# A change to a kernel

A Trainium2 kernel in raw Bass. Each change is traced through the code before it is run; then its result is given, and at the end why.

## The inputs

From the reference program:

~~~python
kernel_name = 'mk_prb_d2_jaxref_r8_587b2d'
~~~

The reference program's inputs, by name, type and shape:

~~~text
L0_attn_query: float32 [4, 1024, 128]
L0_attn_key: float32 [4, 256, 128]
L0_attn_value: float32 [4, 256, 128]
L0_attn_in_proj_weight: float32 [384, 128]
L0_attn_out_proj_weight: float32 [128, 128]
L0_ffn_w_gate: float32 [352, 128]
L0_ffn_w_up: float32 [352, 128]
L0_ffn_w_down: float32 [128, 352]
L1_attn_Wq: float32 [128, 128]
L1_attn_Wk: float32 [128, 128]
L1_attn_Wv: float32 [128, 128]
L1_attn_Wo: float32 [128, 128]
L1_attn_bo: float32 [128]
L1_attn_Wconv: float32 [128, 128, 3]
L1_ffn_gate_w: float32 [128, 8]
L1_ffn_bias: float32 [8]
L1_ffn_up_w: float32 [8, 128, 512]
L1_ffn_up_b: float32 [8, 512]
L1_ffn_down_w: float32 [8, 512, 128]
L1_ffn_down_b: float32 [8, 128]
L1_ffn_sw_up: float32 [128, 512]
L1_ffn_sb_up: float32 [512]
L1_ffn_sw_down: float32 [512, 128]
L1_ffn_sb_down: float32 [128]
~~~

## The kernel

This version passes the check below. Parts that the changes do not touch are left out, as marked.

~~~python
from contextlib import ExitStack
import concourse.bass as bass
from concourse import mybir
ALU = mybir.AluOpType
ACT = mybir.ActivationFunctionType
F32 = mybir.dt.float32
BF16 = mybir.dt.bfloat16
F32R = mybir.dt.float32r
I32 = mybir.dt.int32
U32 = mybir.dt.uint32
AX = mybir.AxisListType
P = 128
B, T, E = 4, 1024, 128
H, D = 16, 8
TILES = B * T // P
CHUNK = 512
CHUNKS = B * T // CHUNK
CT = CHUNK // P
INNER = 352
FPB = 16
STRIDE = 3
KEYS1 = 1 + (T - STRIDE) // STRIDE + 1
EXPERTS, HID = 8, 512
HT = HID // P
GH = 4
GROUPS = H // GH
PARTS = 3
PROWS = 6 * D
KROWS = 2 * PROWS
VW = 32
EPS = 1e-5
LOW0 = -1e30
LOW1 = -1e9
EXPONENT = 0x7F800000
MAGIC = 1.5 * 2.0 ** 22
START = 1
TUNING = [(8, 2800, 600, 1500, 1000), (10, 2800, 600, 2400, 1000)]
FIXED = 48
COUNTS = {
    "project": """
        xn_ready xq_steps xn_turned xnt_copied q_projected k_projected v_projected xq_turned xqt_copied
        qk_copied heads_done rests_done middles_done tails_done v_copied
        q_stored0 q_stored1 k_stored0 k_stored1""",
    "ffn": """
# ... lines 45 to 51 stand in the diff
        conv_copied k_projected k_copied v_projected v_copied k_stored router_steps sigmoid_done
        conv_split""",
    "experts": """
        x_split o_staged w_staged up_done gelu_done heads_act heads_dve tails_done down_done
        wt_turned wt_copied wide_done wide_copied sums_read adds_done y_turned o_turned ot_copied projected
        x_added res_steps res_ready out_stored""",
}
COUNTS["attention0"] = COUNTS["attention1"] = COUNTS.pop("attention")
EXPERT_ORDER = [EXPERTS] + list(range(EXPERTS))
BIAS_ROWS = 96
RAW = 3
CUTS = [(which, i) for i in range(EXPERTS + 1) for which in ("up", "down")]
def weight_source(io, which, i):
    e = EXPERT_ORDER[i]
    if which == "up":
        return io["up_w"][:, e, :] if e < EXPERTS else io["sw_up"]
    return (io["down_w"][:, e, :, :] if e < EXPERTS else io["sw_down"]).rearrange("p h e -> p (h e)")
def prime(sp, semaphores):
    for semaphore in semaphores.values():
        sp.sem_inc(semaphore, START)
def wait_apart(eng, semaphore, value, passed):
    eng.wait_ge(semaphore, value)
    eng.sem_inc(passed, 1)
def fp4_scales(eng, x, amax, scale, inverse, step, base):
    eng.tensor_reduce(amax, x, AX.X, ALU.max, apply_absolute_value=True).then_inc(step, 1)
    eng.wait_ge(step, base + 1)
    eng.tensor_scalar(scale, amax, 1.0 / 6.0, 1e-12, ALU.mult, ALU.max).then_inc(step, 1)
# ... lines 79 to 83 left out
def fp4_round(eng, x, v, m, scale, inverse, out, step, base, out_free=None):
    blocks = x.shape[1]
    wide = [x.shape[0], blocks, FPB]
# ... lines 87 to 99 left out
def prepare_weights(nc, io, sb):
    with ExitStack() as ctx:
        def tmp(name, shape, dt=F32):
            return ctx.enter_context(nc.sbuf_tensor(name, shape, dt))
        def sem(name):
            return ctx.enter_context(nc.semaphore(name))
# ... lines 106 to 116 left out
        built, shaped, w_step, w_turned, w_copied = (
            sem("built"), sem("shaped"), sem("w_step"), sem("w_turned"), sem("w_copied"))
# ... lines 119 to 124 left out
        def _(sp):
            for counts in sb["counts"].values():
                prime(sp, counts)
            x_view = io["x"].rearrange("b (g p) e -> p (b g) e", p=P)
            for b in range(B):
                tiles = slice(b * T // P, (b + 1) * T // P)
                sp.dma_start(sb["x"][:, tiles, :], x_view[:, tiles, :]).then_inc(x_in[b], 16)
            sp.wait_ge(w_zero, 1)
            for n, w in enumerate((io["w_gate"], io["w_up"])):
                for t in range(3):
                    rows = min(P, INNER - t * P)
                    sp.dma_start(flat[0:rows, (3 * n + t) * P:(3 * n + t + 1) * P],
                                 w[t * P:t * P + rows, :]).then_inc(w_in, 16)
            sp.dma_start(flat[:, 6 * P:6 * P + INNER], io["w_down"]).then_inc(w_in, 16)
            sp.dma_start(sb["wqkv"][:, :], io["wqkv"]).then_inc(qkv_in, 16)
            loads = [(sb["wout"][:, :], io["wout"]),
                     (sb["wq1"][:, :], io["wq1"]), (sb["wk1"][:, :], io["wk1"]), (sb["wv1"][:, :], io["wv1"]),
                     (sb["wo1"][:, :], io["wo1"]), (sb["wconv"][:, :, :], io["wconv"]),
                     (sb["gw"][:, :], io["gate_w"]), (sb["gbias"][:, :], io["gate_bias"]),
                     (sb["bo"][:, :], io["bo"]), (sb["upb"][:, 0:EXPERTS, :], io["up_b"]),
                     (sb["upb"][:, EXPERTS, :], io["sb_up"]), (sb["dnb"][0:BIAS_ROWS, :], io["down_b"])]
            for dst, src in loads:
                sp.dma_start(dst, src).then_inc(sb["later_in"], 16)
            for c in range(RAW):
                sp.dma_start(sb["raw"][c][:, :], weight_source(io, *CUTS[c])).then_inc(sb["raw_in"][c], 16)
            sb["later_loads"] = len(loads)
            sp.wait_ge(qkv_in, 16)
        @block.gpsimd
        def _(pool):
# ... lines 154 to 185 stand in the diff
            pool.wait_ge(moment_steps, 6)
            pool.tensor_scalar(var[:, :], var[:, :], 1.0, EPS, ALU.mult, ALU.add).then_inc(root_steps, 1)
            pool.wait_ge(root_steps, 1)
            pool.tensor_tensor(sb["rstd"][:, :], var[:, :], sb["minus_half"][:, 0:TILES], ALU.pow).then_inc(root_steps, 1)
        @block.vector
        def _(dve):
            dve.memset(flat, 0.0).then_inc(w_zero, 1)
            for g in range(TILES):
                if g % (T // P) == 0:
                    dve.wait_ge(x_in[g // (T // P)], 16)
                dve.bn_stats(stats[:, g, :], sb["x"][:, g, :]).then_inc(stats_done, 1)
            dve.wait_ge(stats_done, TILES)
            moments(dve, stats, sb["mean"][:, :], var[:, :], mtmp[:, :], moment_steps, 0)
            dve.wait_ge(w_in, 16 * 7)
            fp4_scales(dve, wn[:, :, :], wam[:, :], wsc[:, :], winv[:, :], w_step, 0)
            fp4_round(dve, wn[:, :, :], wv[:, :, :], wm[:, :, :], wsc[:, :], winv[:, :], wn[:, :, :],
                      w_step, 4).then_inc(w_step, 1)
        @block.tensor
        def _(pe):
            pe.wait_ge(shaped, 2)
            pe.wait_ge(w_step, 10)
            for n in range(2):
                for t in range(3):
                    last = pe.transpose(gt[n][:, t * P:(t + 1) * P], flat[:, (3 * n + t) * P:(3 * n + t + 1) * P],
                                        sb["ident"][:, :])
                last.then_inc(w_turned, 1)
# ... lines 212 to 248 left out
def store_parts(sp, where, rows, parts, first, count, stored):
    for row, part in enumerate(rows):
        dst = where[:, row, :, :, bass.ds(first, count)].rearrange("g d a t -> g (d a) t")
        sp.dma_start(dst, parts[:, part, :]).then_inc(stored, 16)
def load_operands(sp, sb, dram, layer, keys, b, g):
    loaded = sb["loaded"][layer][g]
    for odd in range(2):
        r0 = PROWS * odd
        for product, n in Q_ROW_PARTS:
            src = dram[f"q{layer}"][2 * g + odd, 0:n, :, :, bass.ds(b * T, T)].rearrange("n d a t -> (n d) a t")
            sp.dma_start(sb["qp"][g][r0 + product * D:r0 + (product + n) * D, odd:GH:2, 0:T], src).then_inc(loaded, 16)
        src = dram[f"k{layer}"][2 * g + odd, :, :, :, bass.ds(b * keys, keys)].rearrange("n d a t -> (n d) a t")
        sp.dma_start(sb["kp"][g][r0:r0 + PROWS, :, 0:keys], src).then_inc(loaded, 16)
def normalise_project(nc, sb, dram):
    with ExitStack() as ctx:
        def tmp(name, shape, dt=F32):
            return ctx.enter_context(nc.sbuf_tensor(name, shape, dt))
        def bank(name):
            return ctx.enter_context(nc.psum_tensor(name, [P, 512], F32))
# ... lines 268 to 275 left out
        parts.append([spare[:, i * PARTS * CHUNK:(i + 1) * PARTS * CHUNK].rearrange("p (r t) -> p r t", r=PARTS)
# ... lines 277 to 281 left out
        X = sb["x"]
# ... lines 283 to 296 left out
        def _(pool):
            with pool.Fori(0, CHUNKS // 2) as pair:
                for par in range(2):
                    n = 2 * pair + par
# ... lines 301 to 312 left out
        def _(sp):
            with sp.Fori(0, CHUNKS // 2) as pair:
                for par in range(2):
                    n = 2 * pair + par
                    for i, (where, rows, stored) in enumerate((("q0", range(PARTS), "q_stored"),
# ... lines 318 to 320 left out
                        store_parts(sp, dram[where], rows, parts[par][i], n * CHUNK, CHUNK,
# ... lines 322 to 325 left out
        def _(pe):
# ... lines 327 to 338 left out
            def project(n):
                pe.wait_ge(s["xnt_copied"], START + n + 1)
                for i, done in enumerate(("q_projected", "k_projected")):
# ... lines 342 to 357 left out
        def _(act):
# ... lines 359 to 366 left out
            def project(pair, par):
                n = 2 * pair + par
                for i, (done, stored, count, scale) in enumerate((("q_projected", "q_stored", Q_STORES, D ** -0.5),
# ... lines 370 to 373 left out
                    act.wait_ge(s[f"{stored}{par}"], START + count * pair)
# ... lines 375 to 387 left out
            with act.Fori(1, CHUNKS // 2) as pair:
                for par in range(2):
                    n = 2 * pair + par
                    copy_xn(n)
                    copy_xq(n - 1)
                    project(pair, par)
            copy_xq(CHUNKS - 1)
def quantised_ffn(nc, sb, dram):
    with ExitStack() as ctx:
        def tmp(name, shape, dt=F32):
            return ctx.enter_context(nc.sbuf_tensor(name, shape, dt))
        def bank(name):
            return ctx.enter_context(nc.psum_tensor(name, [P, 512], F32))
# ... lines 401 to 417 left out
        def _(sp):
# ... lines 419 to 421 left out
            for g in range(GROUPS):
                sp.wait_ge(s["operand_cleared"], START + g + 1)
                load_operands(sp, sb, dram, 0, T, 0, g)
        @block.gpsimd
        def _(pool):
            def stage(i):
                pool.wait_ge(s["gate_up_done"], START + 2 * i)
                pool.tensor_copy(xs[:, :], sb["big"][:, bass.ds(i * 2 * P, 2 * P)]).then_inc(s["x_staged"], 1)
            for g in range(GROUPS):
                stage(g)
                pool.memset(sb["qp"][g][0:KROWS, :, :], 0.0).then_inc(s["operand_cleared"], 1)
            with pool.Fori(GROUPS, PAIRS) as i:
                stage(i)
        @block.tensor
        def _(pe):
# ... lines 437 to 454 left out
            def down(i):
                pe.wait_ge(s["y_added"], START + i)
                for u in range(2):
                    pe.wait_ge(s["hqt_copied"], START + 4 * i + 2 * u + 2)
                    for k in range(3):
                        rows = min(P, INNER - k * P)
                        last = pe.matmul(p_down[:, u * P:(u + 1) * P], hqt[0:rows, u, k, :], sb["wd"][0:rows, k, :],
# ... lines 462 to 522 left out
class Geometry:
    def __init__(self, layer):
        self.layer = layer
        self.keys = T if layer == 0 else KEYS1
        self.key_tiles = -(-self.keys // P)
        self.fills, self.steps = [], []
        for qt in range(T // P):
            if layer == 0:
                lead, width = (CHUNK if qt >= CT else 0), P * (qt % CT + 1)
                if lead:
                    for j in range(GH):
                        self.fills.append(dict(heads=[j], qt=qt, k0=0, width=CHUNK, mask=None, partial=True))
                mask_w, mask_r = P, 0
            else:
                lead, width = 0, (P * qt + P - 1) // STRIDE + 1
                mask_w, mask_r = width - P * qt // STRIDE, P * qt % STRIDE
            per = 4 if width <= 128 else 2 if width <= 256 else 1
            for j in range(0, GH, per):
                self.fills.append(dict(heads=list(range(j, j + per)), qt=qt, k0=lead, width=width,
                                       mask=(mask_r, mask_w), partial=False))
        for c in range(T // CHUNK):
            last_key = (c + 1) * CHUNK - 1 if layer == 0 else ((c + 1) * CHUNK - 1) // STRIDE
            reach = P if layer == 0 else P * STRIDE
            for kt in range(last_key // P + 1):
                first_q = kt * reach - c * CHUNK
                off = max(0, first_q)
                end = min(CHUNK, first_q + reach)
                mask = (off - first_q, end - off) if end > off else None
# ... lines 551 to 560 stand in the diff
        if first:
            return ([("fill", 0, k, 0) for k in range(self.F)]
                    + [(what, 0, 0, 0) for what in ("tail", "turn_max", "copy_max")]
                    + [("fill", 1, k, 0) for k in range(self.lead)])
        out, now, starts = [], 0, []
        def put(cost, *entry):
            nonlocal now
            out.append((now, entry))
            now += cost
        def weigh(before, half):
            g, n = before
            st = self.steps[n]
            halves = self.halves(st)
            if half < len(halves):
                put(4 * (halves[half][1] - halves[half][0] + FIXED), "weigh", g, n, half)
                if st["last"] and half == len(halves) - 1:
                    put(0, "end", g, st["c"], 0)
                    out.append((now + self.out_time, ("turn_out", g, st["c"], 0)))
                    out.append((now + self.out_time + self.scale_time, ("scale_out", g, st["c"], 0)))
        before = None
        for g in range(GROUPS):
            starts.append(now)
            for n, st in enumerate(self.steps):
                for pair in range(2):
                    put(self.pair_cost(st), "pair", g, n, pair)
                    if before:
                        weigh(before, pair)
                before = (g, n)
            put(0, "next_load", g, 0, 0)
        starts.append(now)
        for half in range(2):
            weigh(before, half)
        length = now / GROUPS
        cost = [len(f["heads"]) * f["width"] + FIXED for f in self.fills]
        for g in range(1, GROUPS if last else GROUPS + 2):
            for k in range(self.F):
                if (g == 1 and k < self.lead) or (g == GROUPS + 1 and k >= self.lead):
                    continue
                at = starts[g - 1] + length * (sum(cost[:k]) - sum(cost[:self.lead])) / sum(cost)
                out.append((at, ("fill", g, k, 0)))
                if k == self.F - 1:
                    out.append((at + 1, ("tail", g, 0, 0)))
                    out.append((at + self.tail_time, ("turn_max", g, 0, 0)))
                    out.append((at + self.tail_time + self.copy_time, ("copy_max", g, 0, 0)))
# ... lines 605 to 614 stand in the diff
        def sem(name):
            return ctx.enter_context(nc.semaphore(f"a{layer}_{name}"))
        RING = 3
        probs = [tmp(f"probs{i}", [P, GH, CHUNK]) for i in range(RING)]
        tops = [tmp(f"tops{i}", [P, GH, T // P]) for i in range(2)]
        tops_lead = [tmp(f"tops_lead{i}", [P, GH, T // P - CT]) for i in range(2)]
        top_rest = tmp("top_rest", [P, GH, T // P])
        top_parts = tmp("top_parts", [P, PARTS, GH, T // P], BF16)
        top_rows = tmp("top_rows", [PARTS * GH * (T // P), P], BF16)
        o_raw = tmp("o_raw", [P, CHUNK])
        inv_sum = tmp("inv_sum", [P, CT, GH])
        p_s = [ctx.enter_context(nc.psum_tensor(f"a{layer}_ps{i}", [P, 512], F32)) for i in range(2)]
        p_st = [ctx.enter_context(nc.psum_tensor(f"a{layer}_pst{i}", [P, 2, 512], F32)) for i in range(2)]
        p_o = ctx.enter_context(nc.psum_tensor(f"a{layer}_po", [P, 512], F32))
        p_turn = ctx.enter_context(nc.psum_tensor(f"a{layer}_pt", [P, 512], F32))
        s = sb["counts"][f"attention{layer}"]
        block = ctx.enter_context(nc.Block())
        def batches(eng, body):
            with eng.Fori(0, B - 1) as b:
                body(b, geo.batch_schedule(False, False), False)
            body(B - 1, geo.batch_schedule(False, True), True)
        @block.sync
        def _(sp):
            def run(b, schedule, last):
                for what, g, k, part in schedule:
                    n = b * GROUPS + g
                    if what == "copy_max":
                        sp.wait_ge(s["maxima_copied"], START + n + 1)
                        sp.dma_start(sb["qp"][g % GROUPS][KROWS:KROWS + PARTS, :, :].rearrange("r j t -> r (j t)"),
                                     top_rows[:, :]).then_inc(s["maxima_stored"], 16)
                    if what == "next_load" and not last:
                        sp.wait_ge(s["scores_t_ready"], START + 2 * S * (n + 1))
                        load_operands(sp, sb, dram, layer, geo.keys, b + 1, g)
            run(0, geo.batch_schedule(True, False), True)
            batches(sp, run)
        @block.gpsimd
        def _(pool):
            def stage(b, g):
                n = b * GROUPS + g
                kt, full = geo.key_tiles, geo.keys // P
                f0 = g % GROUPS * GH * D
                v0 = (b if isinstance(g, int) and g < GROUPS else b + 1) * kt
                dst = sb["vh"][g % 2]
                last = pool.tensor_copy(dst[:, 0:full, :, 0:D],
                                        v_all[:, bass.ds(v0, full), f0:f0 + GH * D]
                                        .rearrange("p k (j d) -> p k j d", d=D))
                if full < kt:
                    last.then_inc(s["v_staged"], 1)
                    rows = geo.keys - full * P
                    last = pool.tensor_copy(dst[0:rows, full, :, 0:D],
                                            v_all[0:rows, bass.ds(v0 + full, 1), f0:f0 + GH * D]
                                            .rearrange("p k (j d) -> p (k j) d", d=D))
# ... lines 667 to 678 stand in the diff
        def _(pe):
            def fill(b, g, k):
                f, slot = geo.fills[k], g % GROUPS
                at = (b * GROUPS + g) * F + k
                if k == 0:
                    pe.wait_ge(sb["loaded"][layer][slot], 16 * LOADS * (b + g // GROUPS + 1))
                if not (isinstance(b, int) and g == 0 and k < 2):
                    pe.wait_ge(s["maxima_done"], START + at - 1)
                bank, w, nh = p_s[(g * F + k) % 2], f["width"], len(f["heads"])
                room = 512 // nh
                if f["mask"]:
                    r, mw = f["mask"]
                    out = bank[:, :].rearrange("p (h k) -> p h k", h=nh)[:, :, w - mw:w]
                    pe.matmul(out, sb["identb"][:, :], mask_s[r][:, 0:mw].unsqueeze(1).broadcast_to([P, nh, mw]),
                              start=True, stop=False, skip_group_check=True)
                for i, j in enumerate(f["heads"]):
                    last = pe.matmul(bank[:, i * room:i * room + w],
                                     sb["qp"][slot][0:KROWS, j, f["qt"] * P:(f["qt"] + 1) * P],
                                     sb["kp"][slot][0:KROWS, j // 2, f["k0"]:f["k0"] + w],
                                     start=not f["mask"], stop=True, skip_group_check=True)
                last.then_inc(s["scores_ready"], 1)
            def pair(b, g, k, half, local):
                st, slot = geo.steps[k], g
                n = b * GROUPS + g
                if k == 0 and half == 0:
                    pe.wait_ge(s["maxima_stored"], START + 16 * (n + 1))
# ... lines 705 to 721 stand in the diff
                n = b * GROUPS + g
                if half == 0:
                    if k == 0:
                        pe.wait_ge(s["v_staged"], START + VS * (n + 1))
# ... lines 726 to 731 stand in the diff
                    last = pe.matmul(p_o[VW * j:VW * (j + 1), c0:c1], sb["vh"][g % 2][0:st["rows"], st["kt"], j, :],
                                     probs[local % RING][0:st["rows"], j, c0:c1],
                                     start=st["first"] and half == 0, stop=st["last"], tile_position=(0, VW * j),
                                     skip_group_check=True)
                if half == len(halves) - 1:
                    last.then_inc(s["pv_done"], 1)
            def run(b, schedule, last):
                turned, outs = 1, 0
                for what, g, k, part in schedule:
                    n = b * GROUPS + g
                    if what == "fill":
                        fill(b, g, k)
                    if what == "pair":
                        pair(b, g, k, part, g * S + k)
                    if what == "weigh":
                        weigh(b, g, k, part, g * S + k)
                    if what == "turn_max":
                        pe.wait_ge(s["split_steps"], START + geo.split * (n + 1))
                        pe.wait_ge(s["o_done"], START + b * 2 * GROUPS + outs)
                        pe.transpose(p_turn[0:top_rows.shape[0], 0:P // 2].bitcast(BF16),
                                     top_parts[:, :, :, :].rearrange("p a j q -> p (a j q)"),
                                     sb["identb"][:, :]).then_inc(s["maxima_turned"], 1)
                        turned += 1
                    if what == "turn_out":
                        pe.wait_ge(s["o_copied"], START + 2 * n + k + 1)
                        pe.wait_ge(s["maxima_copied"], START + b * GROUPS + turned)
                        pe.wait_ge(s["o_done"], START + 2 * n + k)
# ... lines 759 to 761 left out
                        last_t.then_inc(s["o_turned"], 1)
                        outs += 1
            def first(schedule):
                for what, g, k, part in schedule:
                    if what == "fill":
                        fill(0, g, k)
                    if what == "turn_max":
                        pe.wait_ge(s["split_steps"], START + geo.split)
                        pe.transpose(p_turn[0:top_rows.shape[0], 0:P // 2].bitcast(BF16),
                                     top_parts[:, :, :, :].rearrange("p a j q -> p (a j q)"),
                                     sb["identb"][:, :]).then_inc(s["maxima_turned"], 1)
            first(geo.batch_schedule(True, False))
            batches(pe, run)
        @block.scalar
        def _(act):
            def run(b, schedule, last):
                for what, g, k, part in schedule:
                    n = b * GROUPS + g
                    if what == "copy_max":
                        act.wait_ge(s["maxima_turned"], START + n + 1)
                        act.wait_ge(s["maxima_stored"], START + 16 * n)
                        act.activation(top_rows[:, :], p_turn[0:top_rows.shape[0], 0:P // 2].bitcast(BF16), ACT.Copy)\
                            .then_inc(s["maxima_copied"], 1)
                    if what == "pair":
                        st, local = geo.steps[k], g * S + k
                        if part == 0:
                            act.wait_ge(s["pv_done"], START + b * GROUPS * S + max(0, local - RING + 1))
                        act.wait_ge(s["scores_t_ready"], START + 2 * (b * GROUPS * S + local) + part + 1)
                        act.activation(probs[local % RING][0:st["rows"], 2 * part:2 * part + 2, st["off"]:CHUNK],
                                       p_st[part][0:st["rows"], :, st["off"]:CHUNK], ACT.Exp)\
                            .then_inc(s["exp_done"], 1)
                    if what == "end":
                        act.wait_ge(s["pv_done"], START + S * n + 1 + max(
                            i for i, st in enumerate(geo.steps) if st["c"] == k))
                        act.wait_ge(s["o_turned"], START + 2 * n + k)
                        act.activation(o_raw[:, :], p_o[:, :], ACT.Copy).then_inc(s["o_copied"], 1)
            run(0, geo.batch_schedule(True, False), True)
            batches(act, run)
        @block.vector
        def _(dve):
            def fill(b, g, k):
                f = geo.fills[k]
                w, nh, h0 = f["width"], len(f["heads"]), f["heads"][0]
                dve.wait_ge(s["scores_ready"], START + (b * GROUPS + g) * F + k + 1)
                scores = p_s[(g * F + k) % 2][:, :].rearrange("p (h k) -> p h k", h=nh)[:, :, 0:w]
# ... lines 807 to 809 left out
            def tail(b, g):
                n = b * GROUPS + g
                base = geo.split * n
                top = tops[g % 2]
                dve.wait_ge(s["maxima_done"], START + (n + 1) * F)
                if layer == 0:
                    later = top[:, :, CT:T // P]
# ... lines 817 to 830 left out
            def run(b, schedule, last):
                for what, g, k, part in schedule:
                    n = b * GROUPS + g
                    if what == "fill":
                        fill(b, g, k)
                    if what == "tail":
                        tail(b, g)
                    if what == "scale_out":
                        turned = p_turn[:, :].rearrange("p (t j w) -> p t j w", t=CT, w=VW)
                        dve.wait_ge(s["o_turned"], START + 2 * n + k + 1)
                        dve.reciprocal(inv_sum[:, :, :], turned[:, :, :, D]).then_inc(s["inverse_done"], 1)
                        dve.wait_ge(s["inverse_done"], START + 2 * n + k + 1)
                        out = sb["o"][:, bass.ds(b * (T // P) + k * CT, CT), g * GH * D:(g + 1) * GH * D]
                        dve.tensor_tensor(out.rearrange("p t (j d) -> p t j d", d=D), turned[:, :, :, 0:D],
                                          inv_sum[:, :, :].unsqueeze(3).broadcast_to([P, CT, GH, D]), ALU.mult)\
                            .then_inc(s["o_done"], 1)
            run(0, geo.batch_schedule(True, False), True)
            batches(dve, run)
def between_layers(nc, sb, dram):
    BT = T // P
    KT = -(-KEYS1 // P)
    with ExitStack() as ctx:
        def tmp(name, shape, dt=F32):
            return ctx.enter_context(nc.sbuf_tensor("b_" + name, shape, dt))
        def bank(name):
            return ctx.enter_context(nc.psum_tensor("b_" + name, [P, 512], F32))
        o_st, o_t, xn = tmp("o_st", [P, CHUNK]), tmp("o_t", [P, CHUNK]), tmp("xn", [P, CHUNK])
        xnt = tmp("xnt", [P, T])
# ... lines 859 to 871 left out
        X = sb["x"]
# ... lines 873 to 909 left out
        def _(sp):
            def store(b):
                for c in range(2):
                    n = 2 * b + c
                    sp.wait_ge(s["split_steps"], START + 4 * (n + 1))
                    store_parts(sp, dram["q1"], range(PARTS), q_parts[c], b * T + c * CHUNK, CHUNK, s["q_stored"])
# ... lines 916 to 920 left out
            for g in range(GROUPS):
# ... lines 922 to 927 left out
        def _(pe):
            def turn_o(n):
# ... lines 930 to 933 left out
                last.then_inc(s["o_turned"], 1)
# ... lines 935 to 961 left out
            def batch(b):
                pe.wait_ge(s["conv_copied"], START + 2 * b)
                for j in range(STRIDE):
                    last = pe.matmul(p_c[:, 0:KEYS1 - 1], sb["wconv"][:, j, :],
                                     xnt[:, j:j + STRIDE * (KEYS1 - 2) + 1:STRIDE], start=(j == 0), stop=(j == 2))
# ... lines 967 to 972 left out
                for t in range(KT):
                    rows = min(P, KEYS1 - t * P)
                    last = pe.matmul(p_v[0:rows, t * P:(t + 1) * P], kct[:, t * P:t * P + rows], sb["wv1"][:, :],
# ... lines 976 to 981 left out
        def _(act):
            def copy_o(n):
                act.wait_ge(s["o_turned"], START + n + 1)
# ... lines 985 to 998 left out
            def batch(b):
# ... lines 1000 to 1011 left out
                rows = KEYS1 - full * P
                act.activation(sb["v1"][0:rows, bass.ds(b * KT + full, 1), :],
                               p_v[0:rows, full * P:(full + 1) * P].rearrange("p (t f) -> p t f", f=P), ACT.Copy)\
# ... lines 1015 to 1020 left out
        def _(dve):
            def stage_o(n):
                dve.wait_ge(s["o_turned"], START + n)
# ... lines 1024 to 1058 left out
            def batch(b):
# ... lines 1060 to 1070 left out
                at = base + 1 + 2 * BT
                dve.wait_ge(step, START + at)
                dve.tensor_copy(where_f[:, :, :], where[:, :, 0:2]).then_inc(step, 1)
                dve.tensor_tensor(den[:, :], top[:, :, 0], top[:, :, 1], ALU.add).then_inc(step, 1)
                dve.wait_ge(step, START + at + 2)
# ... lines 1076 to 1082 left out
                dve.wait_ge(step, START + at + 5)
                dve.reciprocal(den[:, :], den[:, :]).then_inc(step, 1)
                dve.tensor_tensor(hot[:, :, :], hot[:, :, :], hot2[:, :, :], ALU.add).then_inc(step, 1)
                dve.wait_ge(step, START + at + 7)
                dve.tensor_tensor(hot2[:, :, :], hot[:, :, :], sig[:, :, :], ALU.mult).then_inc(step, 1)
                dve.wait_ge(step, START + at + 8)
# ... lines 1089 to 1093 left out
def experts(nc, sb, io, out):
# ... lines 1095 to 1097 left out
    with ExitStack() as ctx:
        def tmp(name, shape, dt=F32):
            return ctx.enter_context(nc.sbuf_tensor("e_" + name, shape, dt))
        def bank(name):
            return ctx.enter_context(nc.psum_tensor("e_" + name, [P, 512], F32))
        UR, RR, HR = 2, 3, 4
        x_parts = [[tmp(f"x{part}{i}", [P, CHUNK], F32R) for part in "ht"] for i in range(2)]
# ... lines 1105 to 1107 left out
        w_head, w_tail = ({which: tmp(f"{which}_{part}", [P, ALL, 512], F32R) for which in ("up", "down")}
                          for part in ("head", "tail"))
# ... lines 1110 to 1127 left out
        X = sb["x"]
# ... lines 1129 to 1146 left out
        def _(pool):
            def stage_o(n):
                pool.wait_ge(s["o_turned"], START + n)
# ... lines 1150 to 1174 left out
            for part in range(PARTS):
                pool.affine_select(out=select[0:32, :, :], in_=select[0:32, :, :], compare_op=ALU.not_equal, fill=1.0,
                                   base=-ALL * part, pattern=[[-1, ALL], [0, P]], channel_multiplier=1)\
                    .then_inc(selected, 1)
                pool.wait_ge(selected, part + 1)
# ... lines 1180 to 1183 left out
        def _(pe):
            def three_passes(out_, w_h, w_t_, m_head, m_tail, stop=True, start=True):
                pe.matmul(out_, w_h, m_head, start=start, stop=False, skip_group_check=True)
                pe.matmul(out_, w_t_, m_head, start=False, stop=False, skip_group_check=True)
                return pe.matmul(out_, w_h, m_tail, start=False, stop=stop, skip_group_check=True)
            def up(n, par, k, first):
# ... lines 1190 to 1192 left out
                if first and h == 0:
                    pe.wait_ge(cut, 2 * (CUTS.index(("up", i)) + 1))
# ... lines 1195 to 1200 left out
            def down(n, par, k, first):
                i, h = k // HT, k % HT
                if first and h == 0:
                    pe.wait_ge(cut, 2 * (CUTS.index(("down", i)) + 1))
# ... lines 1205 to 1207 left out
                rows = slice(h * P, (h + 1) * P)
                bank_ = p_dn[(i + par) % 2][:, :]
                with_bias = i == 0 and h == HT - 1
                last = three_passes(bank_, w_head["down"][:, i, rows],
                                    w_tail["down"][:, i, rows], heads[k % HR][:, :], tails[k % HR][:, :],
                                    start=h == 0, stop=h == HT - 1 and not with_bias)
                if with_bias:
                    pe.wait_ge(s["wt_copied"], START + n + 1)
                    last = pe.matmul(bank_, bias[:, :], w_t[:, :], start=False, stop=True, skip_group_check=True)
# ... lines 1217 to 1228 left out
            def step(n, par, k, first, after):
# ... lines 1230 to 1236 left out
                if k == 2 and not after:
                    pe.wait_ge(s["w_staged"], START + n + 1)
                    pe.wait_ge(s["ot_copied"], START + n)
                    for t in range(CT):
                        last = pe.transpose(p_t[0:BIAS_ROWS, :].bitcast(BF16)[:, t * P:(t + 1) * P], w_st[:, t, :],
                                            sb["identb"][:, :])
# ... lines 1243 to 1245 left out
                if k == 12 and not after:
# ... lines 1247 to 1250 left out
                    last.then_inc(s["o_turned"], 1)
# ... lines 1252 to 1262 left out
        def _(act):
            def tile(n, k, first):
# ... lines 1265 to 1279 left out
                if k == 13:
                    act.wait_ge(s["o_turned"], START + n + 1)
# ... lines 1282 to 1294 left out
        def _(dve):
# ... lines 1296 to 1305 left out
            def tail(n, k, first):
# ... lines 1307 to 1350 left out
            def step(n, par, k, first, after):
                if not after:
                    tail(n, k, first)
# ... lines 1354 to 1390 left out
            run(dve, step, 12)
        @block.sync
        def _(sp):
            for c in range(RAW, len(CUTS)):
                sp.wait_ge(cut, 2 * (c - RAW + 1))
                sp.dma_start(sb["raw"][c % RAW][:, :], weight_source(io, *CUTS[c])).then_inc(sb["raw_in"][c % RAW], 16)
            with sp.Fori(0, CHUNKS) as n:
                sp.wait_ge(s["res_ready"], START + CT * (n + 1))
                sp.dma_start(out_view[:, bass.ds(n * CT, CT), :], res[:, :, :]).then_inc(s["out_stored"], 16)
            sp.wait_ge(s["out_stored"], START + 16 * CHUNKS)
def build(nc, io, out):
    with ExitStack() as ctx:
        sb = {}
        def keep(name, shape, dt=F32):
            sb[name] = ctx.enter_context(nc.sbuf_tensor(name, shape, dt))
        keep("x", [P, TILES, E])
        keep("big", [P, B * T])
        keep("o", [P, TILES, E])
        for name, n in (("wqkv", 3 * E), ("wout", E), ("wq1", E), ("wk1", E), ("wv1", E), ("wo1", E), ("bo", E),
                        ("gw", EXPERTS), ("gbias", EXPERTS), ("wg", INNER), ("wu", INNER), ("minus_half", TILES),
                        ("ident", P), ("iota8", EXPERTS)):
            keep(name, [P, n])
        keep("mean", [P, TILES])
        keep("rstd", [P, TILES])
        keep("wconv", [P, STRIDE, E])
        keep("wd", [P, 3, P])
# ... lines 1417 to 1425 stand in the diff
        sb["raw_in"] = [ctx.enter_context(nc.semaphore(f"raw_in{i}")) for i in range(RAW)]
        keep("wexp", [P, TILES, EXPERTS + 1])
        sb["counts"] = {stage: {n: ctx.enter_context(nc.semaphore(f"{stage}_{n}")) for n in names.split()}
                        for stage, names in COUNTS.items()}
        sb["loaded"] = [[ctx.enter_context(nc.semaphore(f"loaded{layer}_{g}")) for g in range(GROUPS)]
                        for layer in range(2)]
        sb["passed"] = ctx.enter_context(nc.semaphore("passed"))
        sb["later_in"] = ctx.enter_context(nc.semaphore("later_in"))
        dram = {f"{name}{layer}": nc.dram_tensor(f"{name}{layer}_parts", [2 * GROUPS, rows, D, 2, B * n], BF16,
                                                 kind="Internal").ap()
                for name, rows, layer, n in (("q", PARTS, 0, T), ("k", len(K_ROW_PARTS), 0, T),
                                             ("q", PARTS, 1, T), ("k", len(K_ROW_PARTS), 1, KEYS1))}
        with ExitStack() as attentions:
            sb["v0"] = attentions.enter_context(nc.sbuf_tensor("v0", [P, TILES, E], F32))
            sb["v1"] = attentions.enter_context(nc.sbuf_tensor("v1", [P, B * -(-KEYS1 // P), E], F32))
            sb["qp"] = [attentions.enter_context(nc.sbuf_tensor(f"qp{i}", [KROWS + PARTS, GH, T], BF16)) for i in range(GROUPS)]
            sb["kp"] = [attentions.enter_context(nc.sbuf_tensor(f"kp{i}", [KROWS + PARTS, GH // 2, T], BF16)) for i in range(GROUPS)]
            sb["vh"] = [attentions.enter_context(nc.sbuf_tensor(f"vh{i}", [P, T // P, GH, VW], F32)) for i in range(2)]
            prepare_weights(nc, io, sb)
            normalise_project(nc, sb, dram)
            quantised_ffn(nc, sb, dram)
            attention(nc, sb, dram, 0)
            between_layers(nc, sb, dram)
            attention(nc, sb, dram, 1)
        experts(nc, sb, io, out)
def kernel(**inputs):
# ... lines 1452 to 1455 left out
    rows = lambda v: np.ascontiguousarray(np.broadcast_to(v, (P,) + v.shape))
# ... lines 1457 to 1460 left out
    order = np.arange(E).reshape(GROUPS, 2, 2, D).transpose(0, 2, 3, 1).reshape(E)
    arrays = {
        "x": a["L0_attn_query"],
        "wqkv": a["L0_attn_in_proj_weight"][np.concatenate([order, E + order, 2 * E + np.arange(E)])].T,
        "wout": a["L0_attn_out_proj_weight"].T,
        "w_gate": a["L0_ffn_w_gate"], "w_up": a["L0_ffn_w_up"], "w_down": a["L0_ffn_w_down"],
        "wq1": a["L1_attn_Wq"][order].T, "wk1": a["L1_attn_Wk"][order].T, "wv1": a["L1_attn_Wv"].T, "wo1": a["L1_attn_Wo"].T,
        "wconv": a["L1_attn_Wconv"].transpose(1, 2, 0), "bo": rows(a["L1_attn_bo"]),
        "gate_w": a["L1_ffn_gate_w"], "gate_bias": rows(a["L1_ffn_bias"]),
        "up_w": a["L1_ffn_up_w"].transpose(1, 0, 2), "sw_up": a["L1_ffn_sw_up"],
        "up_b": a["L1_ffn_up_b"].reshape(EXPERTS, HT, P).transpose(2, 0, 1),
        "sb_up": a["L1_ffn_sb_up"].reshape(HT, P).T,
# ... lines 1473 to 1478 left out
    io = {k: nc.dram_tensor("in_" + k, v.shape, mybir.dt.from_np(v.dtype), kind="ExternalInput").ap()
          for k, v in arrays.items()}
    out = nc.dram_tensor("out", (B, T, E), F32, kind="ExternalOutput").ap()
# ... lines 1482 to 1484 left out
~~~

## The check

Each version is built for the chip and then run in the instruction-level simulator with its race detector on. The run must end, and the outputs must be finite and agree with the reference within bounds. A version can fail by a data race, a semaphore race, a deadlock, NaN or inf, wrong values, a read of memory that it has not written, or a refusal by the build. The simulator fills memory that was never written with NaN and refuses most reads of bytes that still belong to an earlier tile.

## Change 1, to the kernel above

~~~diff
--- before.py
+++ after.py
@@ -45,7 +45,7 @@
         operand_cleared x_staged gate_up_done silu_done hidden_steps hq_turned hqt_copied down_done y_added""",
     "attention": """
         scores_ready maxima_done split_steps maxima_turned maxima_copied maxima_stored scores_t_ready
-        exp_done pv_done v_staged o_copied o_turned inverse_done o_done""",
+        exp_done unseen_zeroed pv_done v_staged o_copied o_turned inverse_done o_done""",
     "between": """
         o_staged o_turned ot_copied projected x_added stats_done moment_steps root_steps xn_ready
         xn_turned xnt_copied xnt_saved q_projected q_copied split_steps q_stored logits_done conv_done
@@ -154,32 +154,25 @@
             pool.memset(sb["ident"][:, :], 0.0).then_inc(built, 1)
             pool.memset(sb["identb"][:, :], 0.0).then_inc(built, 1)
             pool.memset(sb["mask_s0"][:, :], 0.0).then_inc(built, 1)
-            pool.memset(sb["mask_t0"][:, :], 0.0).then_inc(built, 1)
             pool.memset(sb["mask_s1"][:, :, :], 0.0).then_inc(built, 1)
-            pool.memset(sb["mask_t1"][:, :], 0.0).then_inc(built, 1)
             pool.memset(sb["minus_half"][:, :], -0.5).then_inc(built, 1)
             for n in range(2):
                 pool.memset(sb["vh"][n][:, :, :, :], 0.0).then_inc(built, 1)
             pool.iota(sb["iota8i"][:, :], [[1, EXPERTS]], base=0, channel_multiplier=0).then_inc(built, 1)
-            pool.wait_ge(built, 10)
+            pool.wait_ge(built, 8)
             for name in ("ident", "identb"):
                 pool.affine_select(out=sb[name][:, :], in_=sb[name][:, :], compare_op=ALU.not_equal, fill=1.0,
                                    base=0, pattern=[[-1, P]], channel_multiplier=1).then_inc(shaped, 1)
             pool.affine_select(out=sb["mask_s0"][:, :], in_=sb["mask_s0"][:, :], compare_op=ALU.is_ge, fill=LOW0,
                                base=0, pattern=[[-1, P]], channel_multiplier=1).then_inc(shaped, 1)
-            pool.affine_select(out=sb["mask_t0"][:, :], in_=sb["mask_t0"][:, :], compare_op=ALU.is_ge, fill=LOW0,
-                               base=0, pattern=[[1, P]], channel_multiplier=-1).then_inc(shaped, 1)
             for r in range(STRIDE):
                 m = sb["mask_s1"][:, r, :]
                 pool.affine_select(out=m, in_=m, compare_op=ALU.is_ge, fill=LOW1, base=r,
                                    pattern=[[-STRIDE, m.shape[1]]], channel_multiplier=1).then_inc(shaped, 1)
-            m = sb["mask_t1"][:, :]
-            pool.affine_select(out=m, in_=m, compare_op=ALU.is_ge, fill=LOW1, base=0,
-                               pattern=[[1, m.shape[1]]], channel_multiplier=-STRIDE).then_inc(shaped, 1)
             for n in range(2):
                 pool.memset(sb["vh"][n][:, :, :, D:D + 1], 1.0).then_inc(shaped, 1)
             pool.tensor_copy(sb["iota8"][:, :], sb["iota8i"][:, :]).then_inc(shaped, 1)
-            pool.wait_ge(shaped, 4 + STRIDE + 1 + 2 + 1)
+            pool.wait_ge(shaped, 3 + STRIDE + 2 + 1)
             for s in range(GROUPS):
                 pool.memset(sb["kp"][s][KROWS:KROWS + PARTS, :, :], 1.0).then_inc(operands_set, 1)
                 pool.wait_ge(operands_set, s + 1)
@@ -551,10 +544,11 @@
                 self.steps.append(dict(c=c, kt=kt, rows=min(P, self.keys - kt * P), off=off, mask=mask,
                                        first=kt == 0, last=kt == last_key // P))
         self.F, self.S = len(self.fills), len(self.steps)
+        self.masked = [n for n, st in enumerate(self.steps) if st["mask"]]
         self.split = 5 if layer == 0 else 4
         self.lead, self.tail_time, self.copy_time, self.out_time, self.scale_time = TUNING[layer]
     def pair_cost(self, st):
-        return 2 * (CHUNK - st["off"] + FIXED + (st["mask"][1] + FIXED if st["mask"] else 0))
+        return 2 * (CHUNK - st["off"] + FIXED)
     def halves(self, st):
         return [(st["off"], CHUNK)] if st["off"] >= CHUNK // 2 else [(st["off"], CHUNK // 2), (CHUNK // 2, CHUNK)]
     def batch_schedule(self, first, last):
@@ -605,10 +599,9 @@
         return [e for _, e in sorted(out, key=lambda x: x[0])]
 def attention(nc, sb, dram, layer):
     geo = Geometry(layer)
-    F, S = geo.F, geo.S
+    F, S, M = geo.F, geo.S, len(geo.masked)
     v_all = sb[f"v{layer}"]
     mask_s = [sb["mask_s0"][:, :]] if layer == 0 else [sb["mask_s1"][:, r, :] for r in range(STRIDE)]
-    mask_t = sb[f"mask_t{layer}"]
     with ExitStack() as ctx:
         def tmp(name, shape, dt=F32):
             return ctx.enter_context(nc.sbuf_tensor(f"a{layer}_{name}", shape, dt))
@@ -667,12 +660,21 @@
                 last.then_inc(s["v_staged"], 1)
             stage(0, 0)
             stage(0, 1)
+            def zero_unseen(b, g, k, half):
+                st, n = geo.steps[k], b * GROUPS + g
+                m0, mw = st["mask"]
+                seen = probs[(g * S + k) % RING][0:st["rows"], 2 * half:2 * half + 2, st["off"]:st["off"] + mw]
+                pool.wait_ge(s["exp_done"], START + 2 * (b * GROUPS * S + g * S + k) + half + 1)
+                pool.affine_select(out=seen, in_=seen, compare_op=ALU.is_ge, fill=0.0, base=m0,
+                                   pattern=[[0, 2], [1, mw]], channel_multiplier=-1 if layer == 0 else -STRIDE)\
+                    .then_inc(s["unseen_zeroed"], 1)
             def run(b, schedule, last):
-                for g in range(GROUPS):
-                    if last and g >= GROUPS - 2:
-                        continue
-                    pool.wait_ge(s["pv_done"], START + S * (b * GROUPS + g + 1))
-                    stage(b, g + 2)
+                for what, g, k, part in schedule:
+                    if what == "pair" and geo.steps[k]["mask"]:
+                        zero_unseen(b, g, k, part)
+                    if what == "end" and k == T // CHUNK - 1 and not (last and g >= GROUPS - 2):
+                        pool.wait_ge(s["pv_done"], START + S * (b * GROUPS + g + 1))
+                        stage(b, g + 2)
             batches(pool, run)
         VS = 1 if geo.keys % P == 0 else 2
         @block.tensor
@@ -705,17 +707,11 @@
                 pe.wait_ge(s["exp_done"], START + 2 * (b * GROUPS * S + local) + half - (1 if local or half else 0))
                 off = st["off"]
                 for i in range(2):
-                    out = p_st[half][0:st["rows"], i, :]
-                    if st["mask"]:
-                        m0, mw = st["mask"]
-                        pe.matmul(out[:, off:off + mw], sb["identb"][:, 0:st["rows"]], mask_t[:, m0:m0 + mw],
-                                  start=True, stop=False, skip_group_check=True)
-                for i in range(2):
                     last = pe.matmul(p_st[half][0:st["rows"], i, off:CHUNK],
                                      sb["kp"][slot][0:KROWS + PARTS, half, st["kt"] * P:st["kt"] * P + st["rows"]],
                                      sb["qp"][slot][0:KROWS + PARTS, 2 * half + i,
                                                     st["c"] * CHUNK + off:(st["c"] + 1) * CHUNK],
-                                     start=not st["mask"], stop=True, skip_group_check=True)
+                                     start=True, stop=True)
                 last.then_inc(s["scores_t_ready"], 1)
             def weigh(b, g, k, half, local):
                 st = geo.steps[k]
@@ -726,6 +722,8 @@
                     if st["first"]:
                         pe.wait_ge(s["o_copied"], START + 2 * n + st["c"])
                     pe.wait_ge(s["exp_done"], START + 2 * (b * GROUPS * S + local + 1))
+                    if st["mask"]:
+                        pe.wait_ge(s["unseen_zeroed"], START + 2 * (M * n + geo.masked.index(k) + 1))
                 halves = geo.halves(st)
                 c0, c1 = halves[half]
                 for j in range(GH):
@@ -1417,9 +1415,7 @@
         keep("iota8i", [P, EXPERTS], I32)
         keep("identb", [P, P], BF16)
         keep("mask_s0", [P, P], BF16)
-        keep("mask_t0", [P, P], BF16)
         keep("mask_s1", [P, STRIDE, P // STRIDE + 2], BF16)
-        keep("mask_t1", [P, STRIDE * P], BF16)
         keep("upb", [P, EXPERTS + 1, HT])
         keep("dnb", [P, E])
         sb["raw"] = [ctx.enter_context(nc.sbuf_tensor(f"raw{i}", [P, 512], F32)) for i in range(RAW)]
~~~

### Trace

1. The hunks in order.
   - COUNTS: one new semaphore, `unseen_zeroed`, in attention0 and attention1.
   - Set-up on Pool: memsets and selects of `mask_t0` and `mask_t1` go; `built` becomes 8; `shaped` becomes `3 + STRIDE + 2 + 1`.
   - Geometry: new `self.masked`; `pair_cost` loses the mask term, which moves schedule times.
   - attention head: `M`, no `mask_t`.
   - Pool in attention: `zero_unseen` on `probs`, and `run` now walks the schedule.
   - PE `pair`: mask matmul into `p_st` removed; scores use `start=True, stop=True`.
   - PE `weigh`: new wait on `unseen_zeroed`.
   - build: two tensors removed.

2. Set-up counts. `built` increments left: ident, identb, mask_s0, mask_s1, minus_half, two `vh`, iota8i = 8, the new wait value. `shaped`: ident and identb 2, mask_s0 1, three residues 3, two `vh` columns 2, iota8 1 = 9, and 3+3+2+1 = 9. PE's `pe.wait_ge(shaped, 2)` still means ident and identb, because these two selects stay first. `mask_t` has no reader left in the printed lines; the left-out parts of the DVE code cannot be checked, but the one printed reader was the removed matmul. Space only shrinks.

3. Semaphore start and budget. `prime` increments every semaphore of `sb["counts"]`, so `unseen_zeroed` starts at START = 1, and the PE wait includes START. COUNTS holds 19 + 9 + 30 + 27 + 23 = 108 names; with 8 `loaded`, 3 `raw_in` and a few more this is well under the 256 that the Trainium skill's overview gives.

4. Masked steps, layer 0. c=0: kt 0..3 give first_q 0, 128, 256, 384, each with mask (0, 128). c=1: kt 0..3 have first_q -512..-128, off 0, end at most 0, no mask; kt 4..7 are masked. S = 12, M = 8. Layer 1: KEYS1 = 342, last tile 86 rows. c=0: kt0 mask (0, 384), kt1 off 384 mask (0, 128). c=1: kt0 none; kt1 first_q -128, mask (128, 256); kt2 off 256, mask (0, 256). S = 5, M = 4.

5. Is the predicate the same mask? The old one was `pattern=[[1, P]], channel_multiplier=-1`, sliced at `m0:m0+mw`: keep if m0+i-p >= 0. The new one has base m0, inner step 1, multiplier -1 or -3: the same test. Layer 1, c=1, kt1: key 127 needs 128+i >= 381, i >= 253, inside mw = 256; columns after that are all visible. Columns before `off` are neither scored nor weighed. The pattern shape [2, mw] matches the slice `2 * half:2 * half + 2, st["off"]:st["off"] + mw`.

6. Can the exponential of an unseen score spoil anything? The maxima come from masked scores (`mask_s` stays), so unseen entries can exceed 1. The row sum comes from the ones column of `vh` through the weighing matmul, which reads after the select, so numerator and sum both see 0. A masked entry formerly gave exp(-1e9) or exp(-1e30) = 0, the same value. Overflow needs an unseen score about 88 above the visible maximum; scores carry `D ** -0.5` and come from normalised rows. The input magnitudes are not printed, so a small doubt stays.

7. Legality. `probs` is F32 in SBUF, partitions start at 0; Pool touches no PSUM. A zero step in a select pattern already occurs as `[[-1, ALL], [0, P]]`.

8. Pool after ACT. Exp of step local, part h is increment number 2*(b·G·S+local)+h+1. Pool waits `START + 2 * (b * GROUPS * S + g * S + k) + half + 1`. For b=0, g=0, k=0, half 0: 2. For b=3, g=3, k=11, half 1, layer 0: 1+2·191+2 = 385, the final value (192 steps, two each, plus 1). `probs[(g * S + k) % RING]` matches ACT's `probs[local % RING]`.

9. PE after Pool. Pool increments 2M times per group, in schedule order of "pair". PE waits `START + 2 * (M * n + geo.masked.index(k) + 1)`. First: 3, after both halves of step 0. Middle: layer 0, n=5, k=9 (index 5): 1+2·(40+6) = 93, which is 80 for five groups, 12 for six masked steps and the prime. Last: n=15, index 7: 257, the final count. The wait stands under `half == 0`, and half 0 is always scheduled first. After the prime, all increments are Pool's alone.

10. Could ACT overwrite a ring slot while Pool still writes it? ACT on part 0 waits `pv_done` for `local - RING + 1` steps of the batch, i.e. the slot's previous user. That PE matmul waited for `unseen_zeroed` of its step. So Pool write, PE read, ACT write is a chain. At the start of a batch local = 0 waits for all earlier batches' `pv_done`; part 1 follows part 0 on ACT's queue.

11. Do neighbours on Pool collide? The GPSIMD page says that consecutive Pool instructions do not fence the cores. Two adjacent selects touch different halves or ring slots, and `stage` touches `vh` and `v_all`; no Pool operation here reads what the preceding one wrote. The next use of a slot passes through PE and ACT waits.

12. Does the walk deadlock? Layer 0's last step has off 384, one half, so "end" of group g falls after pair (g+1, 0, 0) and before pair (g+1, 0, 1). Pool zeroes (g+1, 0, 0), waits `pv_done` START+12·(n+1), then stages g+2. PE emits `weigh(g, 11, 0)` after pair (g+1, 0, 0); it needs zeroing of (g, 11), already issued by Pool, and exp, which ACT serves. PE next needs Pool at weigh (g+1, 0), after pair (g+1, 1, 0), later than the staging. Maxima and loads wait on nothing of Pool. Layer 1's last step has off 256, also one half. Ties in the sort keep append order.

13. Is every staging still done? "end" with k = 1 occurs once per group, for g 0..3 inside the batch, since the trailing weigh loop emits group 3's. `stage(b, g + 2)` for g = 2, 3 takes batch b+1; the final batch skips these two. That equals the old loop. The `first` schedule has no pair and no end, so Pool's skipping it loses nothing.

14. PE scores. Index i picks one of the two banks of `p_st[half]`; each matmul is a complete group over off:512, at most one bank. The PSUM page says `first_mm` overwrites its outputs, and ACT reads exactly off:512 and the same rows. The slot's previous reader is still covered by the `exp_done` wait. Group checking now sees only closed single-matmul groups.

15. Schedule shift. Lower `pair_cost` moves fills relative to pairs for every engine alike. Could a fill be moved before its operands or a turn out of order? `turn_max` counts `turned` and `turn_out` counts `outs` while walking, and all engines share one list; waits are by absolute counts. A new order could cross for `top_rows`/`p_turn`, but `tail` offsets per group (1500 and 1000 cycles, or 2400 and 1000) still leave `copy_max` after `turn_max`. Each group's maxima come from fills placed about one group earlier, and pairs only got cheaper, so a group is shorter: layer 0 loses 2·2·176·8 = 5632 cycles per group. Pair cost is 4·(sum of 512-off, 4608, + 576) = 20736 and weigh about 4·(4608 + 48 per half, roughly 20 halves) = 22000, so length is near 43000. The last fill is at start of the previous group plus almost that length less the 8-fill lead share; tail plus copy is 2500, well before the next start. Layer 1: weigh and pair costs for 5 steps (1920 columns) total near 17500, 10 lead fills; 3400 cycles again fits. No cycle arises.

16. Weighing. No fault was found. The riskiest new access is Pool's in-place select on `probs` between ACT's write and PE's read; it is closed by `pe.wait_ge(s["unseen_zeroed"], START + 2 * (M * n + geo.masked.index(k) + 1))`. Remaining doubts are the reordered schedule and score magnitude. The forecast is that the version passes.

Verdict before the run: it passes the check (chance of passing: 86 in 100).

### Result

The version failed with a data race.

~~~text
PsumBankConflict: PSUM bank conflict (core 0): PE WRITE(a1_ps1) and the earlier DVE READ(a1_ps1) both use PSUM bank 1, partitions 0-31, and nothing orders them: the earlier instruction is DVE instruction #1400 and engine PE is only synchronized with DVE instructions through #1399.
Prior Instruction I-11401 : DVE TensorReduce wait:S[attention1_scores_ready]>=R[DVE_tmp_11398] out=[dt.float32@a1_tops1_set+31:[[32, 128], [8, 1]]] in=[dt.float32@a1_ps1_set:[[512, 128], [512, 1], [1, 342]]] op=AluOpType.max axis=AxisListType.X  update:S[attention1_maxima_done]++1
Current Instruction I-9280 :  PE Matmult wait:S[attention1_maxima_done]>=R[PE_tmp_9277] out=[dt.float32@a1_ps1_set+42:[[512, 128], [128, 4], [1, 44]]] in=[dt.bfloat16@mask_s1_set+88:[[132, 128], [0, 4], [1, 44]], dt.bfloat16@identb_set:[[128, 128], [1, 128]]] start_tensor_calc=True stop_tensor_calc=False tile_size=(128, 128) tile_position=(0, 0) 
~~~

## Trying a fix

DVE's unfinished read is the max of layer 1's fill 16, group 1 (`a1_tops1`+31, width 342); PE's write is the mask of fill 1, group 2 (`mask_s1`+88, width 44). F = 17, so their positions are 33 and 35, both in `a1_ps1`. PE's `START + at - 1` counts 34 maxima, which means fills 0 to 33 only if fills run in order. Without the mask term in `pair_cost`, `length` is 71424/4 = 17856, but the first gap lacks one weigh of 1216: 16640. Relative to the lead offset, fill 16 falls at 17856*6582/6972 = 16857, after group 2's fill 0 at 16640. The order 34, 33 lets 34's maximum stand in for 33's. Formerly it was 21449 against 21504. As long as the waits count fills by index, the repair must keep fills ordered; spacing them by the shortest gap fixes every engine's shared list.

~~~diff
--- before.py
+++ after.py
@@ -585,5 +585,5 @@
         for half in range(2):
             weigh(before, half)
-        length = now / GROUPS
+        length = starts[1] - starts[0]
         cost = [len(f["heads"]) * f["width"] + FIXED for f in self.fills]
         for g in range(1, GROUPS if last else GROUPS + 2):
~~~

The first gap is the shortest, so each group's last fill now precedes the next group's first: layer 1 gives 15709 against 16640, layer 0 41134 against 42304. The counting wait then covers the same bank's previous reader. The moved entries could cause a deadlock, but layer 1's `turn_max` and `copy_max` at about 8077 and 8677 stay clear of the output turns at 4736 and 9600 or later; layer 0 has more room. No count or space changes. Left-out lines and later stages leave some doubt. Chance of passing: 90 in 100.

The patched version passed the check.

The run confirms that the patched version passes the check; it was not run on a chip. The patch cures the fault: fills run in index order again, and all of change 1 stays. It gives up the even spread of fills over the longer gaps, since `length` is now the shortest one, and it adds no wait.

## Why change 1 failed

The deciding rule is in both `fill` bodies: a wait for a count names a particular fill only while fills run in index order. Before the change, only the mask term in `pair_cost` kept that order in layer 1. The PSUM page of the Trainium skill says that a TensorE write and a VectorE read together on one bank and quadrant raise PSUM_COLLISION and spoil reads, so a chip would be exposed too (not run).

The trace in hindsight. Step 15 went wrong. It asked "Could a fill be moved before its operands or a turn out of order?", then checked only tail and copy offsets and closed with "No cycle arises". It also misread those offsets: `TUNING` unpacks to `tail_time` 2800 and `copy_time` 600 in both layers, 3400 together, while 1500 or 2400 and 1000 are `out_time` and `scale_time`, so "tail plus copy is 2500" is false. It never compared the last fill of one group with the first of the next, and took "waits are by absolute counts" as protection although those waits require index order.

The printed test was short: `length` × 390/6972 must exceed the missing final weighing, 1216. The old costs gave about 1271; the new ones give 999. Layer 0 still held: about 1189 against 704.

The same inversion let `tail` for g = 1 pass too early: it waits for 34 maxima, which the maximum of group 2's fill 0 completes, while that of group 1's fill 16 is the 35th. The Trainium skill's VectorE page says that program order alone does not make such a read-after-write safe (not run). The Pool and `unseen_zeroed` counts in steps 8 to 10 recount correctly.

To carry over. When a cost model orders instructions whose semaphore waits use absolute indices, recompute the sort keys at every group boundary after changing a cost, especially where one group is shorter than the average length used for spacing.
